# A change to a kernel

A Trainium2 kernel in raw Bass. Each change is traced through the code before it is run; then its result is given, and at the end why.

## The inputs

From the reference program:

~~~python
kernel_name = 'mk_gnn_ffn_d1_gnn_r32_b0f516'
~~~

The reference program's inputs, by name, type and shape:

~~~text
x: float32 [3125, 256]
src: int32 [53125]
dst: int32 [53125]
L0_gnn_Wq: float32 [256, 256]
L0_gnn_bq: float32 [256]
L0_gnn_Wk: float32 [256, 256]
L0_gnn_bk: float32 [256]
L0_gnn_Wv: float32 [256, 256]
L0_gnn_bv: float32 [256]
L0_gnn_Wskip: float32 [256, 256]
L0_gnn_bskip: float32 [256]
L0_gnn_ln1_g: float32 [256]
L0_gnn_ln1_b: float32 [256]
L0_gnn_W1: float32 [256, 1024]
L0_gnn_b1: float32 [1024]
L0_gnn_W2: float32 [1024, 256]
L0_gnn_b2: float32 [256]
L0_gnn_ln2_g: float32 [256]
L0_gnn_ln2_b: float32 [256]
L0_ffn_Wr: float32 [256, 8]
L0_ffn_br: float32 [8]
L0_ffn_W1: float32 [8, 256, 256]
L0_ffn_b1: float32 [8, 256]
L0_ffn_g1: float32 [8, 256]
L0_ffn_be1: float32 [8, 256]
L0_ffn_m1: float32 [8, 256]
L0_ffn_v1: float32 [8, 256]
L0_ffn_W2: float32 [8, 256, 256]
L0_ffn_b2: float32 [8, 256]
L0_ffn_g2: float32 [8, 256]
L0_ffn_be2: float32 [8, 256]
L0_ffn_m2: float32 [8, 256]
L0_ffn_v2: float32 [8, 256]
L0_ffn_Wo: float32 [8, 256, 256]
L0_ffn_bo: float32 [8, 256]
~~~

## The kernel

This version passes the check below. Parts that the changes do not touch are left out, as marked.

~~~python
from contextlib import ExitStack
import concourse.bass as bass
from concourse import mybir
F32 = mybir.dt.float32
BF16 = mybir.dt.bfloat16
F32R = mybir.dt.float32r
I32 = mybir.dt.int32
ALU = mybir.AluOpType
ACT = mybir.ActivationFunctionType
AX = mybir.AxisListType
P = 128
N, HID, E = 3125, 256, 53125
H, D = 4, 64
FF = 4 * HID
NB, BP = 25, 128
# ... lines 16 to 19 left out
LT = 2
# ... lines 21 to 24 left out
CP = 8
C = STEPS // CP
SG, SP_ = 2, STEPS // 2
W = LT * CP
CR = 4
RING = CR * CP
R = H * W
# ... lines 32 to 34 left out
NEG = -1.0e30
# ... lines 36 to 62 left out
SCALE = float(D) ** -0.5
def held(eng, turn):
    eng.sem_inc(turn, 1)
def project(nc, ctx, io, keep):
    c = ExitStack()
    with c:
        def sb(name, shape, dt=F32):
            return c.enter_context(nc.sbuf_tensor(name, shape, dt))
        def pb(name, shape):
            return c.enter_context(nc.psum_tensor(name, shape, F32))
        def sem(name):
            return ctx.enter_context(nc.semaphore(name))
# ... lines 75 to 94 left out
        before = sb("before", [TP, TG, NB])
# ... lines 96 to 122 left out
        s_st, s_mv, s_ve, s_rs = sem("s_st"), sem("s_mv"), sem("s_ve"), sem("s_rs")
# ... lines 124 to 129 left out
        ident, iotaF, iotaP, one = keep["ident"], keep["iotaF"], keep["iotaP"], keep["one"]
# ... lines 131 to 148 left out
        def _(sp):
# ... lines 150 to 166 left out
            with nc.allow_non_contiguous_dma(reason="one word per edge tile"):
# ... lines 168 to 181 left out
        def _(pool):
# ... lines 183 to 195 left out
            def roots(k):
                a, b = SGRP[k]
                pool.wait_ge(s_mv, b)
# ... lines 199 to 209 left out
            for g in range(SG):
                nc.gpsimd.indirect_dma_start(
                    out=grec[:, g, :], out_offset=None, in_=io["rec"],
                    in_offset=bass.IndirectOffsetOnAxis(ap=tidx[:, g:g + 1], axis=0)).then_inc(s_grec, 16)
# ... lines 214 to 221 left out
        def _(act):
# ... lines 223 to 226 left out
            def part(t):
                act.wait_ge(s_tr, t + 1)
                nc.scalar.activation(acc[:, t, 0:HID], psT[t % 2][:, 0:HID], ACT.Copy).then_inc(s_xt, 1)
            for t in range(NB):
# ... lines 231 to 240 left out
                if t == AT_PLACES:
                    act.wait_ge(s_tabpe, 3)
                    nc.scalar.activation(by_step(keep["srcI"][:, :]), as_made(psX[0], P), ACT.Copy).then_inc(s_srcI, 1)
                    nc.scalar.activation(by_step(keep["startN"][:, :]), as_made(psX[2], P), ACT.Copy)
                if AT_ENDS < t <= AT_ENDS + H:
# ... lines 246 to 249 left out
                    for l in range(LT):
                        nc.scalar.activation(keep["fwd"][:, :, h, 1 + l:W + 1:LT],
                                             psX[3][0:1, l * STEPS:(l + 1) * STEPS].rearrange("p (c j) -> p c j", c=C), ACT.Copy)
# ... lines 253 to 308 left out
        def _(dve):
            dve.wait_ge(s_iota, 2)
            nc.vector.tensor_copy(iotaP[:, :], iop[:, :]).then_inc(s_const, 1)
            nc.vector.tensor_copy(iotaF[:, :], iof[:, :]).then_inc(s_const, 1)
            nc.vector.memset(ones[:, :], 1.0).then_inc(s_const, 1)
            dve.wait_ge(s_const, 3)
            nc.vector.tensor_scalar(ident[:, :], iotaF[:, :], iotaP[:, 0:1], None, ALU.is_equal).then_inc(s_const, 1)
            def stats(t):
                nc.vector.bn_stats(st[:, t, :], xs[:, t, :]).then_inc(s_st, 1)
            def aggregate(t):
                dve.wait_ge(s_st, t + 1)
                nc.vector.bn_aggr(mv[:, t, :], st[:, t, :]).then_inc(s_mv, 1)
# ... lines 321 to 361 left out
                dve.wait_ge(s_const, 7)
                nc.vector.tensor_tensor(first[:, :], psX[0][0:NB, 0:1], iotaP[0:NB, :], ALU.add).then_inc(s_begun, 1)
                dve.wait_ge(s_begun, 1)
                nc.vector.tensor_scalar(begun[:, :], ioSf[:, :], first[:, 0:1], None, ALU.is_ge).then_inc(s_begun, 1)
            def tiles():
                dve.wait_ge(s_tabpe, 2)
                nc.vector.tensor_scalar(bs[:, :], psX[1][0:SP_, 0:SG], -1.0, None, ALU.add).then_inc(s_tile, 1)
                nc.vector.tensor_scalar(keep["brow"][:, :], psX[2][0:1, 0:STEPS], -1.0, None, ALU.add)
                dve.wait_ge(s_tile, 1)
                nc.vector.tensor_tensor(tidx[:, :], ioGf[:, :], bs[:, :], ALU.subtract).then_inc(s_tile, 1)
                nc.vector.tensor_scalar(bm[:, :], bs[:, :], -float(BP), None, ALU.mult).then_inc(s_tile, 1)
                nc.vector.memset(n0row[:, :], NEG)
                nc.vector.memset(one[:, :], 1.0)
            def query_rows():
                dve.wait_ge(s_wqs, 32)
                for k in range(KC):
                    a = HID + k * P
                    nc.vector.tensor_tensor(wqs[:, k, a:a + P], wqs[:, k, a:a + P], ident[:, :], ALU.add)
                dve.wait_ge(s_bqs, 64)
                nc.vector.tensor_copy(bqs[:, :], bqf[:, :]).then_inc(s_const, 1)
                nc.vector.tensor_copy(onesr[:, :], ones[:, 0:1].broadcast_to([P, P]))
                dve.wait_ge(s_const, 8)
                nc.vector.tensor_tensor(bqs[32:33, :], bqf[32:33, :], bqs[32:33, :], ALU.subtract)
            def relative():
                dve.wait_ge(s_grec, 16 * SG)
                dve.wait_ge(s_tile, 3)
                for g in range(SG):
                    nc.vector.tensor_scalar(drel[:, g, :], grec[:, g, TL:2 * TL], bm[:, g:g + 1], None, ALU.add).then_inc(s_rel, 1)
                for l in range(LT):
                    at = 2 * TL + l * P
                    nc.vector.tensor_reduce(mins[:, 0, l, :], grec[:, :, at:at + P], AX.X, ALU.min).then_inc(s_mins, 1)
                    nc.vector.tensor_reduce(mins[:, 1, l, :], grec[:, :, at + 1:at + P], AX.X, ALU.min).then_inc(s_mins, 1)
                    nc.vector.tensor_copy(mins[:, 2, l, :], grec[:, :, at]).then_inc(s_mins, 1)
                dve.wait_ge(s_rel, 2)
                nc.vector.tensor_copy(drelb[:, :, :], drel[:, :, :]).then_inc(s_rel, 1)
                nc.vector.memset(keep["fwd"][:, :, :, 0:1], NEG).then_inc(s_edge, 1)
                nc.vector.memset(keep["bwd"][:, :, :, 0:1], NEG).then_inc(s_edge, 1)
            def places():
                dve.wait_ge(s_tabpe, 3)
                nc.vector.tensor_copy(by_step(keep["dstR"][:, :]), as_made(psX[1], P)).then_inc(s_dstR, 1)
                nc.vector.tensor_scalar(by_step(v1[:, :]), as_made(psX[1], P), 0.0, NEG, ALU.is_lt, ALU.mult).then_inc(s_dstR, 1)
                nc.vector.tensor_scalar(by_step(v2[:, :]), as_made(psX[1], P), BP - 1.0, NEG, ALU.is_gt, ALU.mult).then_inc(s_dstR, 1)
            def ends():
                dve.wait_ge(s_tabpe, 4)
                dve.wait_ge(s_edge, 2)
                nc.vector.tensor_copy(by_step(n0row[:, 0:LT * STEPS]), as_made(psX[1], 1)).then_inc(s_edge, 1)
                nc.vector.tensor_copy(by_step(pbrow[:, :]), as_made(psX[0], 1)).then_inc(s_edge, 1)
                dve.wait_ge(s_dstR, 3)
                nc.vector.tensor_tensor(keep["valN"][:, :], v1[:, :], v2[:, :], ALU.add)
            nxt = n0row[:, 1:LT * STEPS + 1].rearrange("p (c w) -> p c w", w=W)
            pasts = pbrow[:, :].rearrange("p (c w) -> p c w", w=W)
            def backward(h):
                if h == 0:
                    dve.wait_ge(s_edge, 4)
                    nc.vector.tensor_copy(keep["nxt"][:, :, :], nxt)
                nc.vector.tensor_tensor(keep["bwd"][:, :, h, 1:W + 1], pasts[:, :, ::-1], nxt[:, :, ::-1], ALU.add)
            arrived(0)
            for t in range(4):
                stats(t)
            for t in range(4):
                aggregate(t)
            norm(0)
            norm(1)
            dve.wait_ge(s_bkv, 32)
            dve.wait_ge(s_pad, 2)
            for t in range(NB):
                early = [4, 5, 6, 7] if t == 0 else [t + 7] if t + 7 < NB else []
                if t + 2 < 4:
                    norm(t + 2)
                for n in early:
                    arrived(n)
                    stats(n)
                if 4 <= t + 2 < NB:
                    norm(t + 2)
                for n in early:
                    aggregate(n)
                rows(t)
                for p, work in ((AT_RECORDS, records), (AT_FIRSTS, firsts), (AT_INDEX, tiles), (9, query_rows), (AT_RELATIVE, relative),
                                (AT_PLACES, places), (AT_ENDS, ends)):
                    if t == p:
# ... lines 442 to 450 stand in the diff
    c = ExitStack()
    with c:
        def sb(name, shape, dt=F32):
            return c.enter_context(nc.sbuf_tensor(name, shape, dt))
        def pb(name, shape):
            return c.enter_context(nc.psum_tensor(name, shape, F32))
        def sem(name):
            return ctx.enter_context(nc.semaphore(name))
        ident, iotaF, iotaP, one = keep["ident"], keep["iotaF"], keep["iotaP"], keep["one"]
        q3, acc, brow = keep["q3"], keep["acc"], keep["brow"]
        wqs, bqs, onesr = keep["wqs"], keep["bqs"], keep["onesr"]
        s_kvo, s_drel = keep["s_kvo"], keep["s_drel"]
        dstR, valN = keep["dstR"], keep["valN"]
        ring = sb("ring", [P, W, CR + 1, HALFW])
        idx = sb("idx", [P, 2, W], I32)
        stc = sb("stc", [P, 2, H, W])
# ... lines 467 to 473 stand in the diff
        dif = sb("dif", [P, H, W])
        nrow = sb("nrow", [R, P])
        F1 = sb("F1", [R, P])
# ... lines 477 to 484 stand in the diff
        inh = sb("inh", [1, H, W])
        fd = sb("fd", [1, H])
        fm = sb("fm", [1, H])
        fx = sb("fx", [1, H])
        fac = sb("fac", [BP, H])
        qst = sb("qst", [BP, 2, 2 * HID])
        psQ = [pb(f"psQ{b}", [P, 512]) for b in range(NQ)]
        psA = [pb(f"psA{b}", [P, 512]) for b in range(NA)]
        psM = pb("psM", [P, 512])
        psR = pb("psR", [P, 512])
        tails = psR[0:1, 0:H * (W + 1)].rearrange("p (h w) -> p h w", h=H)
        heads = psR[0:1, 256:256 + H * (W + 1)].rearrange("p (h w) -> p h w", h=H)
        GM = 264
        s_set = sem("s_set")
        s_idx, s_stc = sem("s_idx"), sem("s_stc")
        s_kv = [sem(f"s_kv{k}") for k in range(CP)]
        s_bc = [sem(f"s_bc{b}") for b in range(2)]
        s_oht, s_noh = sem("s_oht"), sem("s_noh")
# ... lines 503 to 508 stand in the diff
        s_qres, s_zero = sem("s_qres"), sem("s_zero")
        s_reso = [sem(f"s_reso{b}") for b in range(2)]
        s_w1, s_row, s_hvd, s_res = sem("t_w1"), sem("t_row"), sem("t_hvd"), sem("t_res")
        keep.update(s_w1=s_w1, s_row=s_row, s_hvd=s_hvd, s_res=s_res)
        res_v = io["res"].rearrange("(t p) d -> p t d", p=BP)
        drel_row = io["drel"].rearrange("s l -> (s l)")
        block = c.enter_context(nc.Block())
        def walk(at):
            for place in range(STEPS + ADD_LAG):
                at(place // RING, place % RING, place < RING)
        def live(i, j, fresh, lag=0):
            return 0 <= RING * i + j - lag < STEPS
        def staged(i, j, fresh):
            return live(i, j - j % CP, fresh, CP)
        def onehot(b, k):
            if b < STEPS - NO:
                return oh[:, b % RING % NO, k, :]
            n = b - (STEPS - NO)
            return prod[:, n // 2, (n % 2) * LT * BP + k * BP:(n % 2) * LT * BP + (k + 1) * BP]
        def shared(i, j):
            return RING * i + j >= STEPS
        @block.sync
        def _(sp):
            def fetch(cc, par, fresh):
                if not fresh:
                    sp.wait_ge(s_qe, CP * (cc - 1))
                    sp.wait_ge(s_noh, cc - 1)
                sp.dma_start(ohT[par][:, :], drel_row[bass.ds(cc * (W * P), W * P)].partition_broadcast(BP)
                             ).then_inc(s_bc[par], 16)
            def store(t):
                sp.wait_ge(s_qres, t + 1)
                sp.dma_start(res_v[:, t, :], qst[:, t % 2, HID:2 * HID]).then_inc(s_reso[t % 2], 16)
            sp.wait_ge(s_drel, 16)
            fetch(0, 0, True)
            fetch(1, 1, True)
            for t in range(QEARLY + CP):
                store(t)
            fetch(2, 0, False)
            for t in range(QEARLY + CP, NB):
                store(t)
            fetch(3, 1, False)
            sp.wait_ge(s_qp, NB)
            for b in range(2):
                sp.wait_ge(s_reso[b], 16 * len(range(b, NB, 2)))
            sp.dma_start(wqs[:, :, :].rearrange("p k (t d) -> p (k t) d", d=HID)[:, 0:CH[0], :], res_v[:, 0:CH[0], :]).then_inc(s_res, 16)
            sp.dma_start(keep["gf"][:, :, :].rearrange("p (k q) n -> p k (q n)", k=KC),
                         io["L0_gnn_W1"].rearrange("(k p) n -> p k n", p=P)).then_inc(s_w1, 16)
            for n, a in (("g1b", "ln1_g"), ("be1", "ln1_b")):
                sp.dma_start(keep[n][:, :], io["L0_gnn_" + a].partition_broadcast(BP)).then_inc(s_row, 16)
            sp.dma_start(keep["b2f"][0:2, :], io["L0_gnn_b2"].partition_broadcast(2)).then_inc(s_row, 16)
            sp.dma_start(keep["b1r"][:, :], io["L0_gnn_b1"].rearrange("(c p) -> c p", p=P)).then_inc(s_row, 16)
            sp.dma_start(io["roots"].rearrange("l (q b) -> q l b", b=16), keep["vf"][:, :, :]).then_inc(s_hvd, 16)
            for cc in range(CR, C):
                fetch(cc, cc % 2, False)
            for b in range(2):
                sp.wait_ge(s_reso[b], 16 * len(range(b, NB, 2)))
        @block.gpsimd
        def _(pool):
            def at(i, j, fresh):
                if not live(i, j, fresh):
                    return
                step = RING * i + j
                cc, par = CR * i + j // CP, j // CP % 2
                if j % CP == 0:
                    pool.wait_ge(s_idx, cc + 1)
                if fresh and j == 0:
                    for b in range(KVB):
                        pool.wait_ge(s_kvo[b], 16 * len(range(b, NB, KVB)))
                if not (fresh and j < CP):
                    pool.wait_ge(s_prod, step - CP + 1)
                if not (fresh and j < RING - CP):
                    pool.wait_ge(s_agg, step - (RING - CP) + 1)
                for k in range(LT):
                    nc.gpsimd.indirect_dma_start(
                        out=ring[:, LT * (j % CP) + k, j // CP:j // CP + 2, :].rearrange("p t e -> p (t e)"),
                        out_offset=None, in_=io["kv"],
                        in_offset=bass.IndirectOffsetOnAxis(ap=idx[:, par, LT * (j % CP) + k:LT * (j % CP) + k + 1], axis=0)
                    ).then_inc(s_kv[j % CP], 16)
            walk(at)
            for b in range(LATE, STEPS):
                if b < STEPS - NO:
                    pool.wait_ge(s_agg, b - NO + 1)
                else:
                    pool.wait_ge(s_alpha, STEPS)
                for k in range(LT):
                    last = nc.gpsimd.tensor_scalar(onehot(b, k), iotaF[:, 0:BP], dstR[:, LT * b + k:LT * b + k + 1],
                                                   None, ALU.is_equal)
                last.then_inc(s_ohp, 1)
        @block.scalar
        def _(act):
            def project_out(t):
                act.wait_ge(s_qp, t + 1)
                if t >= 2:
                    act.wait_ge(s_qlo, t - 1)
                    act.wait_ge(s_reso[t % 2], 16 * (t // 2))
                nc.scalar.activation(qst[:, t % 2, :], psA[t % NA][:, :], ACT.Copy).then_inc(s_qres, 1)
                act.wait_ge(s_qres, t + 1)
                nc.scalar.activation(q3[:, 0, t, :], qst[:, t % 2, 0:HID], ACT.Copy).then_inc(s_qhi, 1)
                nc.scalar.activation(acc[:, t, 0:HID].rearrange("p (k n) -> p k n", k=KC),
                                     iotaF[:, :].unsqueeze(1).broadcast_to([P, KC, P]), ACT.Copy, scale=0.0).then_inc(s_zero, 1)
                act.wait_ge(s_qr1, t + 1)
                nc.scalar.activation(q3[:, 1, t, :], qst[:, t % 2, 0:HID], ACT.Copy).then_inc(s_qmid, 1)
            def places(cc, par, fresh):
                if not fresh:
                    act.wait_ge(s_kv[CP - 1], 16 * LT * (cc - 1))
                nc.scalar.activation(idx[:, par, :], keep["srcI"][:, bass.ds(W * cc, W)], ACT.Copy).then_inc(s_idx, 1)
            def starts(m, par):
                nc.scalar.activation(stc[:, par, :, :], keep["startN"][:, bass.ds(W * m, W)].unsqueeze(1).broadcast_to([P, H, W]),
                                     ACT.Copy).then_inc(s_stc, 1)
            places(0, 0, True)
            for t in range(QEARLY):
                project_out(t)
            def at(i, j, fresh):
                if j % CP == 1 and live(i, j - 1, fresh, -CP):
                    places(CR * i + j // CP + 1, (j // CP + 1) % 2, fresh and j < CP)
                if fresh and QEARLY + j < NB:
                    project_out(QEARLY + j)
                m = CR * i + j // CP - 1
                jj = j % CP
                if staged(i, j, fresh):
                    if jj == 0:
# ... lines 630 to 638 stand in the diff
                if live(i, j, fresh, PV_LAG):
                    sj = (j - PV_LAG) % RING
                    bc = CR * i + (j - PV_LAG) // CP
                    act.wait_ge(s_exp, bc + 1)
                    for k in range(LT if shared(i, j) is False else 1):
                        for h in range(H):
                            row = ring[:, LT * (sj % CP) + k, sj // CP, h * HW_:(h + 1) * HW_]
                            last = nc.scalar.activation(row[:, 0:D], row[:, 0:D], ACT.Copy, scale=row[:, D:HW_])
                    last.then_inc(s_pv, 1)
            walk(at)
        @block.tensor
        def _(pe):
            def expand(i, j, fresh):
                step, cc, par, jj = RING * i + j, CR * i + j // CP, j // CP % 2, j % CP
                if jj == 0:
                    pe.wait_ge(s_oht, cc + 1)
                if fresh and j < NB:
                    pe.wait_ge(s_qlo, j + 1)
                if not (fresh and j < NQ):
                    pe.wait_ge(s_prod, step - NQ + 1)
                blk = nc.tensor.value_load(brow[0:1, bass.ds(step, 1)], min_val=0, max_val=NB - 1)
                for k in range(LT):
                    w = LT * jj + k
                    for part in range(3):
                        last = nc.tensor.matmul(psQ[j % NQ][:, k * HID:(k + 1) * HID], ohT[par][:, w * P:(w + 1) * P],
                                                q3[:, part, bass.ds(blk, 1), :].rearrange("p a d -> p (a d)"),
                                                start=(part == 0), stop=(part == 2))
                last.then_inc(s_qe, 1)
            def rest(i, j, fresh):
                m = CR * i + j // CP - 1
                mpar = (j // CP - 1) % 2
                jj = j % CP if staged(i, j, fresh) else None
                if live(i, j, fresh, SUM_LAG):
                    b = RING * i + j - SUM_LAG
                    sj = (j - SUM_LAG) % RING
                    pe.wait_ge(s_pv, b + 1)
                    if b >= STEPS - PV_LAG:
                        pe.wait_ge(s_pvd, b - (STEPS - PV_LAG) + 1)
                    if b < LATE:
                        pe.wait_ge(s_oh, b + 1)
                    else:
                        pe.wait_ge(s_ohp, b - LATE + 1)
                    if fresh and j == SUM_LAG:
                        pe.wait_ge(s_qres, NB)
                    if not (fresh and j < SUM_LAG + NA):
                        pe.wait_ge(s_acc, b - NA + 1)
                    for k in range(LT):
                        last = nc.tensor.matmul(psA[sj % NA][0:BP, 0:HALFW], onehot(b, k),
                                                ring[:, LT * (sj % CP) + k, sj // CP, :], start=(k == 0), stop=(k == LT - 1))
                    last.then_inc(s_agg, 1)
                if jj == 0:
                    pe.wait_ge(s_mv, NV * m + V_ALPHA)
                    pe.wait_ge(s_stc, m + 1)
                    nc.tensor.transpose(psM[0:R, 0:P], alm[:, :, :].rearrange("p h w -> p (h w)"), ident[:, :])
                    nc.tensor.transpose(psM[0:R, P:2 * P], stc[:, mpar, :, :].rearrange("p h w -> p (h w)"),
# ... lines 694 to 702 stand in the diff
                    pe.wait_ge(s_mv, NV * m + V_B1)
                    nc.tensor.matmul(heads[:, :, 0:W], B1[:, 0:1], ident[0:R, 0:R], start=True, stop=True).then_inc(s_mp, 1)
                if jj == 4:
                    pe.wait_ge(s_mv, NV * m + V_FD)
                    nc.tensor.matmul(psR[0:R, 384:385], iv[:, :, :].rearrange("p h w -> p (h w)"), one[0:1, 0:1],
                                     start=True, stop=True).then_inc(s_mp, 1)
                if jj == 5:
                    pe.wait_ge(s_mv, NV * m + V_G)
                    nc.tensor.transpose(psM[:, GM:GM + R], Gm[:, :], ident[0:R, 0:R]).then_inc(s_mp, 1)
# ... lines 712 to 718 stand in the diff
                for k in range(KC):
                    nc.tensor.matmul(psA[t % NA][:, :], acc[:, t, k * P:(k + 1) * P], wqs[:, k, :], start=(k == 0), stop=False)
                nc.tensor.matmul(psA[t % NA][:, :], onesr[:, :], bqs[:, :], start=False, stop=True).then_inc(s_qp, 1)
            for t in range(QEARLY):
                project(t)
            def at(i, j, fresh):
                if live(i, j, fresh):
                    expand(i, j, fresh)
                if fresh and QEARLY + j < NB:
                    project(QEARLY + j)
                if j > 0:
                    rest(i, j - 1, fresh)
                elif not fresh:
                    rest(i - 1, RING - 1, False)
            walk(at)
        @block.vector
        def _(dve):
# ... lines 736 to 741 stand in the diff
                nc.vector.tensor_scalar(ohT[q % 2][:, :], ohT[q % 2][:, :], iotaP[0:BP, 0:1], None, ALU.is_equal).then_inc(s_oht, 1)
                dve.wait_ge(s_oht, cc + 1)
                nc.vector.tensor_scalar(noh[:, q:q + 1], ohT[q % 2][:, 0:1], -1.0, 1.0, ALU.mult, ALU.add).then_inc(s_noh, 1)
            def remainder(t):
                dve.wait_ge(s_qhi, t + 1)
                nc.vector.tensor_tensor(qst[:, t % 2, 0:HID], qst[:, t % 2, 0:HID], q3[:, 0, t, :], ALU.subtract).then_inc(s_qr1, 1)
            def lowest(t):
                dve.wait_ge(s_qmid, t + 1)
                nc.vector.tensor_tensor(q3[:, 2, t, :], qst[:, t % 2, 0:HID], q3[:, 1, t, :], ALU.subtract).then_inc(s_qlo, 1)
            remainder(0)
            remainder(1)
            lowest(0)
            build(0, 0, 0)
            for t in range(2, QEARLY):
                remainder(t)
                lowest(t - 1)
            def maximum(i, j, part):
                m = CR * i + j // CP - 1
                mpar = (j // CP - 1) % 2
                mv, mp = NV * m, NT * m
                at = (j % CP, part)
                def seen(n):
                    dve.wait_ge(s_mv, mv + n)
                if at == (0, 0):
                    dve.wait_ge(s_alpha, CP * m + CP)
                    nc.vector.tensor_tensor(alm[:, :, :], alpha[:, mpar, :, :],
                                            valN[:, bass.ds(W * m, W)].unsqueeze(1).broadcast_to([P, H, W]), ALU.add).then_inc(s_mv, 1)
                if at == (1, 0):
                    dve.wait_ge(s_mp, mp + T_IN)
                    dve.wait_ge(s_nrow, m + 1)
                    nc.vector.tensor_tensor_scan(out=F1[:, :], data0=nrow[:, 0:P], data1=psM[0:R, 0:P], initial=NEG,
                                                 op0=ALU.add, op1=ALU.max).then_inc(s_mv, 1)
                if at == (2, 1):
                    dve.wait_ge(s_mp, mp + T_TAIL)
                    nc.vector.tensor_tensor_scan(out=carry[:, :, :].rearrange("p h w -> p (h w)"),
# ... lines 777 to 791 stand in the diff
                    nc.vector.tensor_tensor_scan(out=B1[:, ::-1], data0=psM[0:R, P + 1:2 * P + 1][:, ::-1], data1=F2[:, ::-1], initial=NEG,
                                                 op0=ALU.add, op1=ALU.max).then_inc(s_mv, 1)
                if at == (4, 1):
                    dve.wait_ge(s_mp, mp + T_HEAD)
                    nc.vector.tensor_tensor_scan(out=back[:, :, :].rearrange("p h w -> p (h w)")[:, ::-1],
                                                 data0=keep["bwd"][:, bass.ds(m, 1), :, :].rearrange("p c h w -> p (c h w)"),
                                                 data1=heads.rearrange("p h w -> p (h w)")[:, ::-1],
                                                 initial=NEG, op0=ALU.add, op1=ALU.max).then_inc(s_mv, 1)
                if at == (4, 2):
                    seen(V_BACK)
# ... lines 802 to 819 stand in the diff
                                            ALU.subtract).then_inc(s_mv, 1)
                if at == (7, 0):
# ... lines 822 to 828 stand in the diff
                now = staged(i, j, fresh)
                if live(i, j, fresh, ADD_LAG):
                    b = step - ADD_LAG
                    blk = nc.vector.value_load(brow[0:1, bass.ds(b, 1)], min_val=0, max_val=NB - 1)
                if live(i, j, fresh):
                    dve.wait_ge(s_kv[jj], 16 * LT * (cc + 1))
                    dve.wait_ge(s_qe, step + 1)
                    if not (fresh and j < 2):
                        dve.wait_ge(s_alpha, step - 1)
                    nc.vector.tensor_tensor(prod[:, j % 2, :].rearrange("p (k d) -> p k d", k=LT),
                                            psQ[j % NQ][:, :].rearrange("p (k d) -> p k d", k=LT),
                                            ring[:, LT * jj:LT * jj + LT, q + 1, 0:HID], ALU.mult).then_inc(s_prod, 1)
                if now:
                    maximum(i, j, 0)
                if shared(i, j) and live(i, j, fresh, PV_LAG):
                    bp = step - PV_LAG
                    sp_ = (j - PV_LAG) % RING
                    dve.wait_ge(s_exp, bp // CP + 1)
                    row = ring[:, LT * (sp_ % CP) + 1, sp_ // CP, :].rearrange("p (h e) -> p h e", h=H)
                    nc.vector.tensor_tensor(row[:, :, 0:D], row[:, :, 0:D], row[:, :, D:HW_].broadcast_to([P, H, D]),
                                            ALU.mult).then_inc(s_pvd, 1)
                if live(i, j, fresh, SUM_LAG - 1) and not shared(i, j):
                    bo = step - SUM_LAG + 1
                    sj = (j - SUM_LAG + 1) % RING
                    if not (fresh and j < SUM_LAG - 1 + NO):
                        dve.wait_ge(s_agg, bo - NO + 1)
                    nc.vector.tensor_tensor(oh[:, sj % NO, :, :], iotaF[:, 0:BP].unsqueeze(1).broadcast_to([P, LT, BP]),
                                            dstR[:, bass.ds(LT * bo, LT)].unsqueeze(2).broadcast_to([P, LT, BP]),
                                            ALU.is_equal).then_inc(s_oh, 1)
                if now:
                    maximum(i, j, 1)
                if jj == 6 and live(i, j, fresh, -CP):
                    build(2 * i + (q + 1) // 2, cc + 1, (q + 1) % CR)
                if live(i, j, fresh, ADD_LAG):
                    sj = (j - ADD_LAG) % RING
                    dve.wait_ge(s_agg, b + 1)
                    if not (fresh and j < ADD_LAG + 1):
                        dve.wait_ge(s_acc, b)
                    if sj % CP == 0:
                        dve.wait_ge(s_resc, CR * i + (j - ADD_LAG) // CP + 1)
                    row = acc[:, bass.ds(blk, 1), :].rearrange("p a d -> p (a d)")
                    nc.vector.tensor_tensor(row, row, psA[sj % NA][0:BP, 0:HALFW], ALU.add).then_inc(s_acc, 1)
                if now:
                    maximum(i, j, 2)
                if live(i, j, fresh):
                    dve.wait_ge(s_prod, step + 1)
                    nc.vector.tensor_reduce(alpha[:, q % 2, :, LT * jj:LT * jj + LT].rearrange("p h w -> p w h"),
                                            prod[:, j % 2, :].rearrange("p (k h d) -> p k h d", k=LT, h=H), AX.X, ALU.add
                                            ).then_inc(s_alpha, 1)
                if fresh and QEARLY + j < NB:
                    remainder(QEARLY + j)
                if fresh and QEARLY + j <= NB:
                    lowest(QEARLY + j - 1)
                if (j - ADD_LAG + 1) % CP == 0 and live(i, j, fresh, ADD_LAG - 1):
                    br = step - ADD_LAG + 1
                    m = CR * i + (j - ADD_LAG + 1) // CP
                    blk = nc.vector.value_load(brow[0:1, bass.ds(br, 1)], min_val=0, max_val=NB - 1)
                    dve.wait_ge(s_mv, NV * m + V_FAC)
                    if fresh and j < ADD_LAG:
                        dve.wait_ge(s_zero, NB)
                    if not (fresh and j < ADD_LAG):
                        dve.wait_ge(s_acc, br)
                    row = acc[:, bass.ds(blk, 1), :].rearrange("p a (h e) -> p (a h) e", h=H)
                    nc.vector.tensor_tensor(row, row, fac[:, :].unsqueeze(2).broadcast_to([BP, H, HW_]), ALU.mult).then_inc(s_resc, 1)
            walk(at)
def tail(nc, ctx, io, keep):
    c = ExitStack()
    with c:
        def sb(name, shape, dt=F32):
            return c.enter_context(nc.sbuf_tensor(name, shape, dt))
        def pb(name, shape):
            return c.enter_context(nc.psum_tensor(name, shape, F32))
        def sem(name):
            return ctx.enter_context(nc.semaphore(name))
        ident, iotaF, iotaP, acc, scT = keep["ident"], keep["iotaF"], keep["iotaP"], keep["acc"], keep["scT"]
        xh = sb("xh", [P, KC, NPAD], F32R)
        xl = sb("xl", [P, KC, NPAD], F32R)
        wm = sb("wm", [P, 4, KC * FF], F32R)
        w1h, w1l = [wm[:, i, :].rearrange("p (k n) -> p k n", k=KC) for i in (0, 1)]
        w2h, w2l = [wm[:, i, :].rearrange("p (m n) -> p m n", m=FC) for i in (2, 3)]
# ... lines 909 to 962 left out
        s_mv = [sem(f"t_mv{k}") for k in range(3)]
# ... lines 964 to 985 left out
        for g in range(NC):
            T_USES += [("sc",)] if g == 1 else []
            T_USES += [("X", g - 2, 0), ("X", g - 2, 1), ("R", g - 2)] if g >= 2 else []
            T_USES += [("T", g + 1, 0), ("T", g + 1, 1)] if g + 1 < NC else []
        for g in (NC - 2, NC - 1):
            T_USES += [("X", g, 0), ("X", g, 1), ("R", g)]
# ... lines 992 to 1140 left out
        def _(act):
            def columns(kind, g, k):
# ... lines 1143 to 1146 left out
                nc.scalar.activation(tf[:, n % 2, 0:cols(g)], psT[:, 0:cols(g)], ACT.Copy)
                high = hTh[:, g % 2, k, 0:cols(g)] if kind == "T" else xh[:, k, tokens(g)]
                nc.scalar.activation(high, psT[:, 0:cols(g)], ACT.Copy).then_inc(s_th, 1)
            def plain(g):
# ... lines 1151 to 1153 left out
                for u in range(size(g)):
                    last = nc.scalar.activation(xn2[:, u, :], acc[:, first(g) + u, 0:HID], ACT.Identity, bias=nm[:, u:u + 1],
                                                scale=rs[:, 2, u:u + 1])
# ... lines 1157 to 1172 left out
            def hidden(layer, i):
                e, g = i // NC, i % NC
                for m in range(KC):
# ... lines 1176 to 1180 left out
                    bias, scale = scT[:, 2 * layer - 1, col:col + 1], scT[:, 2 * layer - 2, col:col + 1]
                    nc.scalar.activation(gf[:, n % 4, 0:cols(g)], ps, ACT.Relu, bias=bias, scale=scale).then_inc(s_ev, 1)
            def weight_high(e, l):
                n = 4 + 3 * e + l
                act.wait_ge(s_we[n % 4], 16 * (n // 4 + 1))
                nc.scalar.activation(half(e, l, 0), we[:, n % 4, :].rearrange("p (k n) -> p k n", k=KC), ACT.Copy).then_inc(s_wh, 1)
            def exponent(part, a, b):
                act.wait_ge(s_lg, LG_DONE[part])
                nc.scalar.activation(lg[:, a:b, :], lg[:, a:b, :], ACT.Exp).then_inc(s_ex, 1)
            def w1_high(q):
                nc.scalar.activation(w1h[:, q // 2, (q % 2) * CW:(q % 2 + 1) * CW], gf[:, q, :], ACT.Copy).then_inc(s_wh, 1)
# ... lines 1192 to 1196 left out
            for q in range(4):
                act.wait_ge(s_we[q], 16)
                nc.scalar.activation(w2h[:, 2 * q:2 * q + 2, :], we[:, q, :].rearrange("p (m n) -> p m n", m=2), ACT.Copy).then_inc(s_wh, 1)
# ... lines 1200 to 1233 left out
        def _(pe):
# ... lines 1235 to 1258 left out
            def router(g):
                bank_free(("R", g))
# ... lines 1261 to 1361 left out
            def keep_busy(n):
                for _ in range(n):
                    nc.tensor.matmul(psF[3][:, :].rearrange("p (a n) -> p a n", a=4), ident[:, :],
                                     iotaF[:, :].unsqueeze(1).broadcast_to([P, 4, P]), start=True, stop=True)
# ... lines 1366 to 1411 left out
        def _(dve):
# ... lines 1413 to 1416 left out
            def values(g):
# ... lines 1418 to 1435 left out
                last.then_inc(s_mv[0], 1)
                dve.wait_ge(s_mv[0], g + 1)
# ... lines 1438 to 1460 left out
            def second_stats(g):
# ... lines 1462 to 1469 left out
                last.then_inc(s_mv[1], 1)
                dve.wait_ge(s_mv[1], g + 1)
# ... lines 1472 to 1480 left out
            def second_norm(g):
# ... lines 1482 to 1496 left out
                last.then_inc(s_mv[2], 1)
                dve.wait_ge(s_mv[2], g + 1)
# ... lines 1499 to 1506 left out
            def logits(g):
                n = size(g)
                got = psT[:, 0:2 * NE * n].rearrange("p (u e) -> p u e", u=n)
                dve.wait_ge(s_pt, t_at["R", g] + 1)
# ... lines 1511 to 1514 left out
            def softmax_in(part, a, b):
                g = (NC - 3, NC - 1)[part]
                dve.wait_ge(s_pd, td_at["R", g] + 1)
# ... lines 1518 to 1587 left out
            nc.vector.tensor_scalar(ones2[:, :], iotaF[:, :], 0.0, 1.0, ALU.mult, ALU.add)
# ... lines 1589 to 1660 left out
def build(nc, io):
# ... lines 1662 to 1667 left out
    with ExitStack() as ctx:
        keep = {}
        def sb(stack, name, shape, dt=F32):
            keep[name] = stack.enter_context(nc.sbuf_tensor("k_" + name, shape, dt))
        sb(ctx, "ident", [P, P])
        sb(ctx, "iotaF", [P, P])
        sb(ctx, "iotaP", [P, 1])
        sb(ctx, "one", [1, 1])
# ... lines 1676 to 1684 left out
        with ExitStack() as summed:
            sb(summed, "acc", [BP, NB, HALFW])
            with ExitStack() as graph:
# ... lines 1688 to 1693 left out
                for n in ("dstR", "startN", "valN"):
                    sb(graph, n, [P, LT * STEPS])
                for n in ("fwd", "bwd"):
                    sb(graph, n, [1, C, H, W + 1], BF16)
                sb(graph, "nxt", [1, C, W], BF16)
# ... lines 1699 to 1719 left out
~~~

## The check

Each version is built for the chip and then run in the instruction-level simulator with its race detector on. The run must end, and the outputs must be finite and agree with the reference within bounds. A version can fail by a data race, a semaphore race, a deadlock, NaN or inf, wrong values, a read of memory that it has not written, or a refusal by the build. The simulator fills memory that was never written with NaN and refuses most reads of bytes that still belong to an earlier tile.

## Change 1, to the kernel above

~~~diff
--- before.py
+++ after.py
@@ -442,9 +442,8 @@
                         work()
                 if AT_ENDS < t <= AT_ENDS + H:
                     backward(t - AT_ENDS - 1)
-(V_ALPHA, V_F1, V_CARRY, V_INH, V_CIN, V_F2, V_B1, V_BACK, V_IV, V_FD, V_FMIN, V_OH0, V_NEXT, V_BIN, V_G,
- V_DIFF, V_FAC) = range(1, 18)
-NV = 17
+(V_ALPHA, V_F1, V_CARRY, V_F2, V_B1, V_BACK, V_IV, V_FD, V_G, V_DIFF, V_FAC) = range(1, 12)
+NV = 11
 (T_IN, T_TAIL, T_CARRY, T_HEAD, T_IV, T_OUT, T_FAC) = range(1, 8)
 NT = 7
 def attend(nc, ctx, io, keep):
@@ -467,7 +466,7 @@
         ohT = [sb(f"ohT{b}", [BP, W * P], BF16) for b in range(2)]
         noh = sb("noh", [BP, CR])
         oh = sb("oh", [P, NO, LT, BP])
-        oh0 = sb("oh0", [1, BP])
+        orow = sb("orow", [1, BP])
         prod = sb("prod", [P, 2, LT * HID])
         alpha = sb("alpha", [P, 2, H, W])
         alm = sb("alm", [P, H, W])
@@ -477,8 +476,6 @@
         F2 = sb("F2", [R, P])
         B1 = sb("B1", [R, P])
         Gm = sb("Gm", [R, P])
-        cin = sb("cin", [R, 1])
-        bin_ = sb("bin_", [R, 1])
         carry = sb("carry", [1, H, W + 1])
         back = sb("back", [1, H, W + 1])
         iv = sb("iv", [1, H, W])
@@ -503,6 +500,7 @@
         s_qe, s_prod, s_alpha = sem("s_qe"), sem("s_prod"), sem("s_alpha")
         s_mv, s_mp = sem("s_maxv"), sem("s_maxp")
         s_nrow, s_exp, s_fx, s_resc = sem("s_nrow"), sem("s_exp"), sem("s_fx"), sem("s_rescaled")
+        s_drop, s_inh = sem("s_drop"), sem("s_inh")
         s_pvd = sem("s_pv_dve")
         s_pv, s_oh, s_ohp, s_agg, s_acc = sem("s_pv"), sem("s_oh"), sem("s_oh_pool"), sem("s_agg"), sem("s_acc")
         s_qp, s_qhi, s_qr1, s_qmid, s_qlo = sem("s_qp"), sem("s_qhi"), sem("s_qr1"), sem("s_qmid"), sem("s_qlo")
@@ -630,9 +628,14 @@
                         starts(m, (j // CP - 1) % 2)
                         act.wait_ge(s_mp, NT * m + T_IN)
                         nc.scalar.activation(nrow[:, 0:P], psM[0:R, P:2 * P], ACT.Copy).then_inc(s_nrow, 1)
+                    if jj == 3:
+                        act.wait_ge(s_mv, NV * m + V_CARRY)
+                        nc.scalar.activation(inh[:, :, :], carry[:, :, 0:W], ACT.Copy).then_inc(s_inh, 1)
                     if jj == 6:
-                        act.wait_ge(s_mv, NV * m + V_FMIN)
-                        nc.scalar.activation(fx[:, :], fm[:, :], ACT.Exp, scale=SCALE).then_inc(s_fx, 1)
+                        act.wait_ge(s_mv, NV * m + V_FD)
+                        nc.scalar.activation(fm[:, :], fd[:, :], ACT.Relu, scale=-1.0).then_inc(s_drop, 1)
+                        act.wait_ge(s_drop, m + 1)
+                        nc.scalar.activation(fx[:, :], fm[:, :], ACT.Exp, scale=-SCALE).then_inc(s_fx, 1)
                         act.wait_ge(s_mv, NV * m + V_DIFF)
                         out = ring[:, :, (j // CP - 1) % CR, :].rearrange("p w (h e) -> p h w e", h=H)[:, :, :, D]
                         nc.scalar.activation(out, dif[:, :, :], ACT.Exp, scale=SCALE).then_inc(s_exp, 1)
@@ -694,9 +697,11 @@
                                         ident[:, :]).then_inc(s_mp, 1)
                 if jj == 1:
                     pe.wait_ge(s_mv, NV * m + V_F1)
+                    if m:
+                        nc.tensor.matmul(tails[:, :, 0], one[0:1, 0:1], carry[:, :, W], start=True, stop=True)
                     nc.tensor.matmul(tails[:, :, 1:W + 1], F1[:, P - 1:P], ident[0:R, 0:R], start=True, stop=True).then_inc(s_mp, 1)
                 if jj == 2:
-                    pe.wait_ge(s_mv, NV * m + V_INH)
+                    pe.wait_ge(s_inh, m + 1)
                     nc.tensor.matmul(psR[0:R, 128:129], inh[:, :, :].rearrange("p h w -> p (h w)"), one[0:1, 0:1],
                                      start=True, stop=True).then_inc(s_mp, 1)
                 if jj == 3:
@@ -712,7 +717,7 @@
                 if jj == 6:
                     pe.wait_ge(s_fx, m + 1)
                     pe.wait_ge(s_mv, NV * m + V_DIFF)
-                    nc.tensor.matmul(psM[0:BP, 400:400 + H], oh0[:, :], fx[:, :], start=True, stop=True).then_inc(s_mp, 1)
+                    nc.tensor.matmul(psM[0:BP, 400:400 + H], orow[:, :], fx[:, :], start=True, stop=True).then_inc(s_mp, 1)
             def project(t):
                 if t >= NA:
                     pe.wait_ge(s_qres, t - NA + 1)
@@ -736,6 +741,7 @@
             nc.vector.memset(psM[0:R, 2 * P:2 * P + 1], 0.0).then_inc(s_set, 1)
             nc.vector.memset(tails, NEG).then_inc(s_set, 1)
             nc.vector.memset(heads, NEG).then_inc(s_set, 1)
+            nc.vector.memset(orow[:, :], 1.0)
             dve.wait_ge(s_set, 3)
             def build(turn, cc, q):
                 dve.wait_ge(s_bc[q % 2], 16 * turn + 16)
@@ -777,15 +783,9 @@
                                                  data0=keep["fwd"][:, bass.ds(m, 1), :, :].rearrange("p c h w -> p (c h w)"),
                                                  data1=tails.rearrange("p h w -> p (h w)"),
                                                  initial=NEG, op0=ALU.add, op1=ALU.max).then_inc(s_mv, 1)
-                if at == (2, 2):
-                    seen(V_CARRY)
-                    nc.vector.tensor_copy(inh[:, :, :], carry[:, :, 0:W]).then_inc(s_mv, 1)
-                if at == (3, 0):
+                if at == (3, 1):
                     dve.wait_ge(s_mp, mp + T_CARRY)
-                    nc.vector.tensor_copy(cin[:, :], psR[0:R, 128:129]).then_inc(s_mv, 1)
-                if at == (3, 1):
-                    seen(V_CIN)
-                    nc.vector.tensor_tensor_scan(out=F2[:, :], data0=nrow[:, 0:P], data1=psM[0:R, 0:P], initial=cin[:, 0:1],
+                    nc.vector.tensor_tensor_scan(out=F2[:, :], data0=nrow[:, 0:P], data1=psM[0:R, 0:P], initial=psR[0:R, 128:129],
                                                  op0=ALU.add, op1=ALU.max).then_inc(s_mv, 1)
                 if at == (3, 2):
                     seen(V_F2)
@@ -802,18 +802,10 @@
                     nc.vector.tensor_tensor(iv[:, :, :], back[:, :, 1:W + 1],
                                             keep["nxt"][:, bass.ds(m, 1), :].broadcast_to([1, H, W]), ALU.add).then_inc(s_mv, 1)
                     nc.vector.tensor_tensor(fd[:, :], tails[:, :, 0], back[:, :, 0], ALU.subtract).then_inc(s_mv, 1)
-                if at == (5, 0):
-                    seen(V_FD)
-                    nc.vector.tensor_scalar(fm[:, :], fd[:, :], 0.0, None, ALU.min).then_inc(s_mv, 1)
-                    nc.vector.tensor_scalar(oh0[:, :], iotaF[0:1, 0:BP], dstR[0:1, bass.ds(W * m, 1)], None,
-                                            ALU.is_equal).then_inc(s_mv, 1)
+                if at == (5, 1):
                     dve.wait_ge(s_mp, mp + T_IV)
-                    nc.vector.tensor_copy(tails[:, :, 0], carry[:, :, W]).then_inc(s_mv, 1)
-                    nc.vector.tensor_copy(bin_[:, :], psR[0:R, 384:385]).then_inc(s_mv, 1)
-                if at == (5, 1):
-                    seen(V_BIN)
                     nc.vector.tensor_tensor_scan(out=Gm[:, ::-1], data0=psM[0:R, P + 1:2 * P + 1][:, ::-1], data1=F2[:, ::-1],
-                                                 initial=bin_[:, 0:1], op0=ALU.add, op1=ALU.max).then_inc(s_mv, 1)
+                                                 initial=psR[0:R, 384:385], op0=ALU.add, op1=ALU.max).then_inc(s_mv, 1)
                 if at == (6, 0):
                     dve.wait_ge(s_mp, mp + T_OUT)
                     nc.vector.tensor_tensor(dif[:, :, :], alm[:, :, :], psM[:, GM:GM + R].rearrange("p (h w) -> p h w", h=H),
@@ -822,7 +814,7 @@
                     dve.wait_ge(s_mp, mp + T_FAC)
                     at_noh = (j // CP - 1) % CR
                     nc.vector.tensor_scalar(fac[:, :], psM[0:BP, 400:400 + H], noh[:, at_noh:at_noh + 1], None,
-                                            ALU.add).then_inc(s_mv, 1)
+                                            ALU.max).then_inc(s_mv, 1)
             def at(i, j, fresh):
                 step = RING * i + j
                 cc, q, jj = CR * i + j // CP, j // CP, j % CP
~~~

### Trace

1. Inventory, in the diff's order.
   - The V_ list shrinks to 11 names and NV becomes 11.
   - `oh0` becomes `orow` [1, BP]. `cin` and `bin_` are dropped.
   - Semaphores `s_drop` and `s_inh` are new.
   - ACT at jj 3 copies `carry` to `inh`. ACT at jj 6 computes `fm` by Relu and `fx` with scale -SCALE.
   - PE at jj 1 gains a matmul into `tails[:, :, 0]` (bank psR) when m is nonzero. PE at jj 2 waits on `s_inh`. PE at jj 6 uses `orow`.
   - DVE gains a memset of `orow`. It loses the `inh`, `cin`, `fm`, `oh0`, tails and `bin_` writes. The two scans take `initial` from psR. `fac` uses max in place of add.

2. V_ numbering. The increments of s_mv per chunk are: (0,0) ALPHA 1, (1,0) F1 2, (2,1) CARRY 3, (3,1) F2 4, (3,2) B1 5, (4,1) BACK 6, (4,2) IV 7 and FD 8, (5,1) G 9, (6,0) DIFF 10, (7,0) FAC 11. That is eleven increments and NV = 11, in the order of the names.

3. Value of `fac`. `fx` = exp(-SCALE * relu(-fd)) = exp(SCALE * min(fd, 0)), at most 1. The matmul of ones with `fx` puts fx on all 128 rows. `noh` is 1 - onehot of the chunk's first edge. On the matching row max(fx, 0) = fx, and on the others max(fx, 1) = 1. The old form gave fx + 0 and 0 + 1, so the values agree. With fd near -1e30, fx is 0 in both forms.

4. `orow` is written by DVE before `dve.wait_ge(s_set, 3)`, and PE reads it after `pe.wait_ge(s_mv, NV * m + V_DIFF)`, an increment much later on the same in-order DVE queue. The first read therefore finds written bytes.

5. New matmul into `tails[:, :, 0]`. K is 1, M is 1, and the output has four columns at step 17 in psR. At m = 1 PE has waited for s_mv 11 + 2 = 13, so the carry of m = 0 (count 3) and the last read of `tails[:, :, 0]` by `fd` (count 8) are done. Does start=True disturb the other columns? It clears bits, not data, as the Trainium skill's PSUM page states, and no group is left accumulating there. The next carry scan waits for T_TAIL, which the following matmul raises, and matmuls complete in program order. At m = 0 the memset NEG remains.

6. The scans' `initial` in PSUM. In (3,1) the tensors are `nrow` (SBUF) and psM, with psR as pointer scalar. In (5,1) they are psM and `F2`. The VectorE rule allows one PSUM tensor input, and pointer scalars do not count. For bank sharing, PE's next psR write after (3,1) waits for V_B1, and after (5,1) it waits for the next chunk's V_F1. Both lie behind the scan's own increment.

7. The `inh` path. Here the producer moved from DVE to ACT, so the place at which each engine reaches it matters. DVE writes carry at place j = 10, part 1 (m = 0). ACT copies it at jj == 3, that is place 11. PE executes `rest(i, j - 1, fresh)`, so its jj == 2 work, which waits `s_inh, m + 1`, stands in place 11 after expand(11) and project. DVE needs T_CARRY at (3,1), also in place 11. Three engines thus meet within one place. Does anything in front of ACT's copy depend on DVE work behind (3,1)?

8. ACT's order at place 11, with fresh true (11 < 32): `if fresh and QEARLY + j < NB: project_out(QEARLY + j)` comes first, then the staged block with the new copy. `project_out(t)` ends with `act.wait_ge(s_qr1, t + 1)`, here t = QEARLY + 11, so s_qr1 must reach QEARLY + 12.
   The increments of s_qr1 come from `remainder(t)` on DVE: QEARLY before the walk, then one per place. After place 10 the count is QEARLY + 11. The twelfth is `remainder(QEARLY + j)` near the end of DVE's `at`, after `maximum(i, j, 1)`.

9. The cycle, followed at place 11:
   - DVE in `maximum(0, 11, 1)` waits s_mp >= 3 (T_CARRY).
   - PE's third s_mp increment waits s_inh >= 1.
   - ACT's increment of s_inh stands behind `act.wait_ge(s_qr1, QEARLY + 12)`.
   - DVE's `remainder(QEARLY + 11)` stands behind that same maximum.
   None can advance, if QEARLY + 11 < 25.

10. The value of QEARLY is in left-out lines; what do printed lines say? SP stores `range(QEARLY + CP)`, then fetches chunk 2, then stores `range(QEARLY + CP, NB)`, a split that suggests QEARLY below 17. The cycle needs QEARLY at most 13. PE waits for `s_qres, NB` at j == SUM_LAG, whose rest runs at place SUM_LAG + 1. The exp of chunk 0 comes at place 14, so SUM_LAG is around 15 or more, and QEARLY of about 8 or 9 already meets that wait. A prologue of 14 or more projections would be needed to escape, which no printed line requires.

11. Did the earlier form have this cycle? The `inh` copy was on DVE at (2,2), place 10, so PE's jj 2 needed nothing from ACT's place 11. Two other ACT products of the staged block are used a place later by DVE: `nrow` at place 8 is needed at (1,0), place 9, and `fx` at place 14 is needed through T_FAC at (7,0), place 15. By then DVE has issued the remainder of the previous place. Of these three, only the new copy is produced and needed in the same place.

12. Remaining places. `fm` is written and read by ACT with `s_drop` at m + 1 between. The next `fd` write is behind the fx, PE and T_FAC chain. `inh` is rewritten only after the next V_CARRY, which follows T_CARRY of the previous chunk. `s_inh` and `s_drop` each have a single incrementing engine. No race shows there.

13. Weighing. Values, ranges and bank use hold. The fault met first is the wait cycle among DVE, PE and ACT at place 11 of the first ring turn, certain on every schedule when QEARLY is 13 or less. The forecast is a deadlock; the doubt left is the unprinted constant.

Verdict before the run: it deadlocks (chance of passing: 17 in 100).

### Result

The version deadlocked.

~~~text
DeadlockException: Deadlock detected!
simulate(): machine quiescent with 16 timeline(s) still parked — deadlock:
  Core 0: ACT waits for DVE, DVE waits for PE, PE waits for ACT.
  Core 0: ACT is stuck at I-3053 (Activation, kernel.py:608): s_qr1 (Sem176) is 20 and must be >= 21. DVE I-15397 (TensorTensor, kernel.py:753) would add 1, but comes 3 instructions after I-15391, where DVE is stuck; 4 more instructions would add to it.
  Core 0: DVE is stuck at I-15391 (TensorScalarPtr, kernel.py:788): s_maxp (Sem161) is 2 and must be >= 3. PE I-5999 (Matmult, kernel.py:705) woul
~~~

## Trying a fix

Step 9 found this. ACT waits in `project_out(20)` for s_qr1 >= 21, so QEARLY is 9. DVE's waiting scan needs s_maxp 3; the message is cut at PE, in the T_CARRY matmul. The copy must precede `project_out`; carry already exists then.

~~~diff
--- before.py
+++ after.py
@@ -620,8 +620,11 @@
                 if j % CP == 1 and live(i, j - 1, fresh, -CP):
                     places(CR * i + j // CP + 1, (j // CP + 1) % 2, fresh and j < CP)
+                m = CR * i + j // CP - 1
+                jj = j % CP
+                if jj == 3 and staged(i, j, fresh):
+                    act.wait_ge(s_mv, NV * m + V_CARRY)
+                    nc.scalar.activation(inh[:, :, :], carry[:, :, 0:W], ACT.Copy).then_inc(s_inh, 1)
                 if fresh and QEARLY + j < NB:
                     project_out(QEARLY + j)
-                m = CR * i + j // CP - 1
-                jj = j % CP
                 if staged(i, j, fresh):
                     if jj == 0:
@@ -629,7 +632,4 @@
                         act.wait_ge(s_mp, NT * m + T_IN)
                         nc.scalar.activation(nrow[:, 0:P], psM[0:R, P:2 * P], ACT.Copy).then_inc(s_nrow, 1)
-                    if jj == 3:
-                        act.wait_ge(s_mv, NV * m + V_CARRY)
-                        nc.scalar.activation(inh[:, :, :], carry[:, :, 0:W], ACT.Copy).then_inc(s_inh, 1)
                     if jj == 6:
                         act.wait_ge(s_mv, NV * m + V_FD)
~~~

At place 11 ACT now needs only V_CARRY, which DVE raises at place 10, before `remainder(19)`. The copy then releases PE's third s_mp increment and DVE's scan, and DVE reaches `remainder(20)`. PE's `project(20)` stands before its wait for s_inh, so ACT's later s_qp wait is met. Counts and space are unchanged. The remaining risk is a fault hidden by the deadlock, in the PSUM `initial` operands or the strided matmul into `tails`; both appear ordered. Chance of passing: 87 in 100.

The patched version passed the check.

The patched version passed, which confirms that moving the copy ahead of `project_out` breaks the cycle; it was not run on a chip. The patch cures the fault and keeps all of the change. The wait for V_CARRY asks nothing new of ACT at place 11: `project_out(19)` already waited for `remainder(19)`, which DVE issues after the carry scan. Both hunks form one move.

## Why change 1 failed

The rule comes from the code: each engine executes its stream in order, and these semaphore waits close a loop. Before the change DVE itself copied `inh` at (2, 2), a place sooner, so PE's jj 2 work needed nothing that ACT issues in place 11. A chip would hang too (not run), since the Trainium skill, on its page Debugging Trainium Hangs, names an unsatisfiable set of semaphore waits as a cause of hangs.

The trace in hindsight. Steps 7 to 9 decided it: the order of place 11 on ACT, DVE and PE, with s_qr1 at QEARLY + 11 and QEARLY + 12 needed. Step 10 rested on left-out lines and an estimate of QEARLY and SUM_LAG; the result settles QEARLY at 9, inside the bound of 13, but not SUM_LAG. The patched version keeps the max form, `orow`, the `tails` matmul and the PSUM `initial` operands, so the check accepts the closures of steps 2 to 6 and 12.

To carry over. When an instruction moves from one engine to another, list every wait that stands before it in the new engine's stream, and check that none needs work which some engine issues only after a wait that depends on the moved instruction, directly or through other engines. Here PE consumes the copy, and DVE, which waits for PE, holds back the remainder that ACT needs.
